# A change to a kernel

A Trainium2 kernel in raw Bass. Each change is traced through the code before it is run; then its result is given, and at the end why.

## The inputs

The reference program's inputs, by name, type and shape:

~~~text
x: float32 [6250, 128]
src: int32 [206250]
dst: int32 [206250]
edge_weight: float32 [206250]
L0_gnn_W: float32 [128, 128]
L0_gnn_W_gate: float32 [128, 1]
L0_gnn_b_gate: float32 [1]
L1_gnn_W: float32 [128, 128]
L1_gnn_b: float32 [128]
L2_gnn_W_msg: float32 [256, 128]
L2_gnn_b_msg: float32 [128]
L2_gnn_W_upd: float32 [256, 128]
L2_gnn_b_upd: float32 [128]
L3_gnn_hyperedge_weight: float32 [6250]
L3_gnn_W: float32 [128, 128]
L3_gnn_b: float32 [128]
L3_gnn_gamma: float32 [128]
L3_gnn_beta: float32 [128]
~~~

## The kernel

This version passes the check below. Parts that the changes do not touch are left out, as marked.

~~~python
from contextlib import ExitStack
import concourse.bass as bass
import numpy as np
from concourse import mybir
from concourse.bass import IndirectOffsetOnAxis
F32, I32, BF16, F16 = mybir.dt.float32, mybir.dt.int32, mybir.dt.bfloat16, mybir.dt.float16
ALU = mybir.AluOpType
ACT = mybir.ActivationFunctionType
AX = mybir.AxisListType
P = 128
NODES, EDGES = 6250, 206250
TILES = -(-NODES // P)
LAST = NODES - (TILES - 1) * P
WD = 2
WCOLS = WD * TILES
GROUPS = 25
# ... lines 17 to 21 left out
WEIGHTS = 2
HOT_SLOTS = 3
ALIGN = 16
SAMPLES = 102
RUN = ALIGN * SAMPLES
ROWS = P * SAMPLES
BLOCKS = P // ALIGN
FILLED = EDGES // RUN
NO_NODE = 16384
FITS = P // ALIGN - 1
LOW = 2048.0
TOGETHER = 4
# ... lines 34 to 39 stand in the diff
THREE = -(-TILES // 3)
PARTS = 2 * P + 2
EPS = 1e-5
SLOTS = 6
LAP = 2 * SLOTS
W_UP, H_UP = 256.0, 64.0
W_MAX, W0_MAX = 2.0, 4.0
SET = 7
FOURS = -(-TILES // 4)
HALVES = 2 * TILE_HOTS
FULL = TILES + TILES % 2
# ... lines 51 to 54 left out
TURN_UNITS = (2, 4, 6, 8, 9, 11, 13, 15)
TURNS = len(TURN_UNITS)
TURN_FIRST = TILES - TURNS
BY_DMA = (HALF_TILES[0], range(HALF_TILES[1].start, TURN_FIRST))
HOMES = (((0, 1), (2, 3)), ((4, 5), (0, 2)), ((1, 3), (4, 0)), ((5, 2), (1, 4)), ((3, 0), (5, 1)), ((2, 4), (3, 5)))
KEYS = 2 * P
# ... lines 61 to 80 left out
    part, at_ = divmod(2 * r, TURNS)
# ... lines 82 to 103 left out
def batch(m):
    return range(m * BATCH, min(m * BATCH + BATCH, GROUPS))
# ... lines 106 to 111 left out
class Chain:
    def __init__(self, eng, sem, start=0):
        self.eng, self.sem, self.start, self.n = eng, sem, start, 0
    def __call__(self, ins):
        self.n += 1
        ins.then_inc(self.sem, 1)
        self.eng.wait_ge(self.sem, self.start + self.n)
    def mark(self, ins):
        self.n += 1
        ins.then_inc(self.sem, 1)
        return self.start + self.n
    def wait(self, n):
        self.eng.wait_ge(self.sem, n)
def gnn_kernel(nc, x, src, dst, edge_weight, w0, wg0, bg0, w1, b1, wm, bm, wu, bu, hyper, w3, b3, gamma, beta, out):
    ctx = ExitStack()
    with ctx:
        sems = {}
        def s(name):
            if name not in sems:
                sems[name] = ctx.enter_context(nc.semaphore(name))
            return sems[name]
        place = [16512]
        def at(name, shape, dt, offset):
            size = int(np.prod(shape[1:])) * ESIZE[dt]
            return nc.alloc_sbuf_tensor_at(name, shape, dt, offset=offset), offset + -(-size // 32) * 32
        def keep(name, shape, dt):
            t, place[0] = at(name, shape, dt, place[0])
            return t
# ... lines 140 to 146 stand in the diff
        X = keep("X", [P, TILES, P], F32)
        ident = keep("ident", [P, P], F32)
        minus16 = keep("minus16", [P, P], F16)
        ident16 = keep("ident16", [P, P], F16)
        w0g = keep("w0g", [P, P + 1], F32)
# ... lines 152 to 159 left out
        stats = keep("stats", [P, TILES, 6], F32)
# ... lines 161 to 173 left out
        iota_c, o = at("iota_c", [P, TILES, WD, 2], F16, o)
        base1 = o
        hot_r, o = at("hot_r", [P, HOT_SLOTS, PAIRS, P, 2], F16, o)
        hot_c, o = at("hot_c", [P, HOT_SLOTS, PAIRS, 1 + WEIGHTS, WCOLS, 2], F16, o)
        stage, o = at("stage", [P, 2, PARTED, P], F16, o)
        wt_at = o
        wt, o = at("wt", [P, 6, WEIGHTS, len(HALF_TILES[1]), P], F16, o)
        g_in, o = at("g_in", [P, 4, 2 * P], F16, o)
# ... lines 182 to 191 stand in the diff
        wraw, r = at("wraw", [P, 7, P], F32, r)
        io_b, r = at("io_b", [P, P, 2], BF16, r)
        before, r = at("before", [P, P], F32, r)
        ones, r = at("ones", [P, P], F32, r)
        diff, r = at("diff", [P, P], I32, r)
        hrows, r = at("hrows", [P, P], F32, r)
# ... lines 198 to 215 stand in the diff
        hist, o = at("hist", [P, GROUPS], F32, o)
        tot, o = at("tot", [P, 3, GROUPS], F32, o)
        bad, o = at("bad", [P, 8], F32, o)
        first, o = at("first", [P, GROUPS], I32, o)
        basei, o = at("basei", [P, GROUPS], I32, o)
        basef, o = at("basef", [P, GROUPS], F32, o)
        gates, o = at("gates", [P, 3 * THREE], F32, o)
        pad_rows, o = at("pad_rows", [1, 2, PADDED - EDGES], I32, o)
# ... lines 224 to 227 left out
        a_turned, _ = at("a_turned", [P, SLOTS // 2, TILES, 2, P], F16, o)
# ... lines 229 to 241 left out
        acc, g = at("acc", [P, TILES, WIDE], F32, base0 + 60 * 1024)
        assert base0 + 60 * 1024 >= base0 + 32000 + TILES * P * 4 and g <= base0 + 2 * TILES * PARTS * 2 + SLOTS * FULL * P * 2
        rows_all, g = at("rows_all", [P, TILES, WIDE], F32, g)
# ... lines 245 to 254 left out
        OT, _ = at("OT", [P, TILES, P], F32, base0)
        ybig, _ = at("ybig", [P, 3, 4, P], F32, o2 - 2 * SET * P * 4)
        ps = ctx.enter_context(nc.psum_tensor("ps", [P, 8, 512], F32))
# ... lines 258 to 282 left out
        def _(sp):
            def run_in(to, of, over, done, nth):
                tail = P - P // 4
                sp.dma_start(to[0:tail, 0:RUN + over], bass.AP(of.tensor, 0, [[RUN, tail], [1, RUN + over]])).then_inc(s(done), 16)
                sp.wait_ge(s("run_pads"), nth)
                sp.dma_start(to[tail:FILLED, 0:RUN + over], bass.AP(of.tensor, tail * RUN, [[RUN, FILLED - tail], [1, RUN + over]])).then_inc(s(done), 16)
                sp.dma_start(to[FILLED:FILLED + 1, 0:EDGES - FILLED * RUN], vec(of[FILLED * RUN:EDGES])).then_inc(s(done), 16)
# ... lines 290 to 339 stand in the diff
                        sp.wait_ge(s(f"meta_in{n}"), 16)
                    for a, b in ((dst, dst_pad), (src, src_pad), (edge_weight.bitcast(I32), w_pad)):
                        sp.dma_start(b[0:EDGES].rearrange("(a b) -> a b", a=15), a.rearrange("(a b) -> a b", a=15)).then_inc(s("pad_in"), 16)
# ... lines 343 to 349 left out
                sp.wait_ge(s("g_stored"), 16 * SET)
                sp.wait_ge(s("meta_stored"), 32 * (BATCHES + 1))
                def hand_on(j, k, c):
                    b, pair = c % 2, pair_of(k, c)
                    if b:
                        sp.wait_ge(s("hot_ready"), j * TILE_HOTS + TILE_HOTS)
                        to = (c // 2 + 2) % 2
# ... lines 357 to 362 left out
                    def turn(a, done, turned):
                        part = slice(a * P, (a + 1) * P)
                        sp.wait_ge(s(done), (j + 1) * HALVES)
                        sp.dma_start(g_in[:, c % 4, part], slab(g_dram, j)[:, part]).then_inc(s(f"g_loaded{b}"), 16)
                        for half, tiles in enumerate(BY_DMA):
                            first = FULL + a * TILES + tiles.start
# ... lines 369 to 374 left out
                for a in range(WEIGHTS):
                    first = FULL + a * TILES + TURN_FIRST
# ... lines 377 to 423 left out
            for n in range(FOURS - 1):
                sp.wait_ge(s("x_out"), n + 1)
                sp.dma_start(out[n * 4 * P:(n + 1) * 4 * P].rearrange("(i p) f -> p i f", p=P), X[:, lot_tiles(n), :]).then_inc(s("out_stored"), 16)
            sp.wait_ge(s("x_out"), FOURS)
            sp.dma_start(out[(TILES - 1) * P:NODES], X[0:LAST, TILES - 1, :]).then_inc(s("out_stored"), 16)
            sp.wait_ge(s("out_stored"), 16 * FOURS)
        @block.gpsimd
        def _(pool):
            g = nc.gpsimd
            g.iota(io_b[:], pattern=[[1, P], [0, 2]], base=0, channel_multiplier=0, allow_small_or_imprecise_dtypes=True).then_inc(s("iotas"), 1)
            g.iota(diff[:], pattern=[[1, P]], base=0, channel_multiplier=-1).then_inc(s("iotas"), 1)
            g.iota(basei[:], pattern=[[-TILES * WD * P, GROUPS]], base=0, channel_multiplier=-TILES * WD).then_inc(s("iotas"), 1)
            g.memset(X[:, TILES - 1, :], 0.0).then_inc(s("x_zero"), 1)
            g.memset(hrows[:], 0.0).then_inc(s("x_zero"), 1)
            g.memset(cols[:, 5:6], EPS).then_inc(s("eps"), 1)
            g.memset(cols[:, 6:7], EPS / (LOW * LOW)).then_inc(s("eps"), 1)
            g.memset(pad_rows[0:1, 0, :], 0).then_inc(s("pads"), 1)
            g.memset(pad_rows[0:1, 1, :], NO_NODE).then_inc(s("pads"), 1)
            g.iota(iota_r[:], pattern=[[1, P], [0, 2]], base=0, channel_multiplier=0, allow_small_or_imprecise_dtypes=True).then_inc(s("iotas"), 1)
# ... lines 443 to 478 stand in the diff
                    pool.wait_ge(s("g_table"), 16 * (ph + 1))
                    with pool.Fori(0, CHUNKS):
                        pool.wait_ge(s("g_pick"), 1)
                        pool.sem_clear(s("g_pick"))
                        g.indirect_dma_start(out=picked[:], out_offset=None, in_=h_dram,
                                             in_offset=IndirectOffsetOnAxis(ap=pick[:, 0:1], axis=0)).then_inc(s(f"g_picked{ph}"), 16)
            branch(pool, layers)
        @block.tensor
        def _(pe):
            mm, tr = nc.tensor.matmul, nc.tensor.transpose
            pe.wait_ge(s("hot_samples"), 1)
# ... lines 490 to 504 stand in the diff
            mm(ps[:, 1, 2 * P:3 * P], wraw[:, 6], wraw[:, 3], start=True, stop=True).then_inc(s("w_ps"), 1)
            for j in range(TILES + 1):
# ... lines 507 to 511 left out
                if j >= 1:
                    t, lot = j - 1, (j - 1) // 3
                    pe.wait_ge(s("h0_copied"), t + 1)
# ... lines 515 to 521 stand in the diff
                with pe.Fori(0, CHUNKS) as c:
                    with pe.Fori(0, TILES) as j:
                        pe.wait_ge(s("g_hot"), (c + ph * CHUNKS) * TILES + j + 1)
                        mm(ps[:, 0, 0:WIDE], one_hot[:], picked[:], start=True, stop=True).then_inc(s("g_mm"), 1)
            def layers(general):
                def sum_some(n, cp, g, both=True):
# ... lines 528 to 531 left out
                    for i in tiles:
                        o = ps[:, 6 + e, (i - tiles.start) * P:(i - tiles.start + 1) * P]
                        for b in range(1 + both):
# ... lines 535 to 538 left out
                            last = mm(o, at_[:, 1], g_in[:, c % 4, 0:P], start=False, stop=True, skip_group_check=True)
# ... lines 540 to 543 left out
                def half_windows(j, b, c, u):
# ... lines 545 to 551 left out
                    if u in TURN_UNITS and later(j, 1):
                        part, first, _ = turned_block(TURN_UNITS.index(u))
                        pe.wait_ge(s("lo_done" if part else "hi_done"), j * HALVES)
                        for x in range(2):
                            last = tr(turn_room(bank + x), stage[:, 1 - b, FULL + part * TILES + first + x], ident16[:])
# ... lines 557 to 599 left out
                for ph in (1, 2, 3, 4):
# ... lines 601 to 611 left out
                    def step(j, k, c, ph=ph, moving=moving):
# ... lines 613 to 636 left out
                        if ph != 3 and on(j, 2):
# ... lines 638 to 642 left out
                            if ph == 1:
                                last = mm(o[:, 0:P], aggt[:, d % SLOTS, 0], w1t[:], start=True, stop=True)
                            elif ph == 2:
                                mm(o[:, 0:P], aggt[:, d % SLOTS, 0], w_s[:], start=True, stop=True)
                                last = mm(o[:, 0:2 * P], aggt[:, d % SLOTS, 1], w_h[:].rearrange("p a f -> p (a f)"), start=False, stop=True, skip_group_check=True)
                            else:
                                last = mm(o[:, 0:P], w3s[:], aggt[:, d % SLOTS, 0], start=True, stop=True)
# ... lines 650 to 658 left out
            for n in range(FOURS):
# ... lines 660 to 663 left out
                for i in range(tiles.stop - tiles.start):
                    last = tr(ps[:, 4 + n % 4, i * P:(i + 1) * P], ybig[:, n % 3, i], ident[:])
                last.then_inc(s("y_turned"), 1)
        @block.vector
        def _(dve):
            v = nc.vector
            tail = P - P // 4
            v.memset(dst_run[tail:P], NO_NODE).then_inc(s("run_pads"), 1)
            v.memset(w_run[tail:P], 0.0).then_inc(s("run_pads"), 1)
            v.memset(src_run[tail:P], 0).then_inc(s("run_pads"), 1)
            dve.wait_ge(s("iotas"), 3)
            v.tensor_scalar(ident[:], diff[:], 0, None, ALU.is_equal)
            v.tensor_scalar(minus16[:], diff[:], 0, -1.0, ALU.is_equal, ALU.mult)
            v.tensor_scalar(ident16[:], diff[:], 0, None, ALU.is_equal)
            v.tensor_scalar(before[:], diff[:], 0, None, ALU.is_gt)
            v.tensor_copy(basef[:], basei[:])
            v.memset(ones[:], 1.0).then_inc(s("consts"), 1)
            dve.wait_ge(s("consts"), 1)
            ch = Chain(dve, s("dve"))
            dve.wait_ge(s("dst_in"), 48)
            runs = dst_run[:, 0:RUN].rearrange("p (n a) -> p n a", a=ALIGN)[:, :, 0]
            v.tensor_scalar(smp[:, 0], runs, 1, P - 1, ALU.logical_shift_right, ALU.bitwise_and)
            ch(v.tensor_scalar(smp[:, 1], runs, 8, None, ALU.logical_shift_right))
            ch(v.tensor_copy(smpf[:], smp[:]))
            sample = lambda a, n: smpf[:, a].rearrange("p (f b) -> p f b", b=2).unsqueeze(2).to_broadcast([P, SAMPLES // 2, n, 2])
# ... lines 689 to 697 stand in the diff
                v.tensor_tensor(t49[:, 0], half(1), half(4), ALU.add)
                v.tensor_tensor(t49[:, 1], half(1), half(4), ALU.subtract)
                c(v.tensor_tensor(t49[:, 2], half(2), half(5), ALU.add))
                v.tensor_tensor(t49[:, 1], t49[:, 1], t49[:, 1], ALU.mult)
                c(v.tensor_scalar(t49[:, 2], t49[:, 2], 1.0 / P, EPS, ALU.mult, ALU.add))
                v.scalar_tensor_tensor(t49[:, 1], t49[:, 1], 0.25, t49[:, 2], ALU.mult, ALU.add).then_inc(s("var"), 1)
# ... lines 704 to 733 stand in the diff
            dve.wait_ge(s("w_ps"), 2)
            v.tensor_copy(w_s[:], ps[:, 1, 0:P])
            v.tensor_copy(w_h[:, 1], ps[:, 1, P:2 * P])
# ... lines 737 to 793 stand in the diff
            def degrees(c, scale=1.0):
                c(v.tensor_copy(indeg[:], extra[:, :, 0]))
                v.tensor_scalar(t49[:, 0], indeg[:], 1.0, None, ALU.max)
                c(v.tensor_scalar(t49[:, 1], indeg[:], 0.0, None, ALU.is_gt))
                c(v.reciprocal(t49[:, 2], t49[:, 0]))
                c(v.scalar_tensor_tensor(binv[:], t49[:, 2], scale, t49[:, 1], ALU.mult, ALU.mult))
            def general_sum(ph):
                to, of = (0, 1) if ph in (0, 4) else (1, 0)
                v.memset(acc[:], 0.0).then_inc(s("g_free"), 1)
# ... lines 803 to 820 left out
            def layers(general):
# ... lines 822 to 839 left out
                def add_some(n, g):
# ... lines 841 to 845 left out
                    v.scalar_tensor_tensor(xs, ps[:, 6 + e, 0:len(tiles) * P], 1.0 / (W_UP * H_UP), xs, ALU.mult, ALU.add).then_inc(s("added"), 1)
# ... lines 847 to 853 left out
                def row_stats(g):
                    dve.wait_ge(s("added"), SUMS * (GROUPS - 1) + g + 1)
                    for i in summed(g):
# ... lines 857 to 868 stand in the diff
                    dve.wait_ge(s("g_parts"), SET)
                    v.tensor_scalar(w_h[:], w_h[:], 1.0 / LOW, None, ALU.mult)
                    tiles_loop(dve, build, 0)
                    for g in range(SUMS - 2, SUMS):
                        add_some(GROUPS - 3, g)
                    for n in (GROUPS - 2, GROUPS - 1):
# ... lines 875 to 879 left out
                def split():
                    for c in range(SET):
                        dve.wait_ge(s("split_h"), c + 1)
                        tiles = slice(c * SET, (c + 1) * SET)
                        v.tensor_scalar(Ha[:, tiles, 0:P], hbig[:, c % 2], 1.0 / LOW, None, ALU.mult).then_inc(s("split_hi"), 1)
                        dve.wait_ge(s("split_hi"), c + 1)
                        v.scalar_tensor_tensor(Ha[:, tiles, P:2 * P], Ha[:, tiles, 0:P], -LOW, hbig[:, c % 2], ALU.mult, ALU.add).then_inc(s("h_ready1"), 1)
                def next_rows(ph, j, c):
                    at_ = lambda n: (j - n, (c - n) % SLOTS)
                    part = lambda to, t, a, z: to[:, t, a:z] if isinstance(t, int) else to[:, bass.ds(t, 1), a:z].rearrange("p a f -> p (a f)")
                    col = lambda to, t: to[:, t:t + 1] if isinstance(t, int) else to[:, bass.ds(t, 1)]
                    to = Hb if ph == 1 else Ha
# ... lines 892 to 901 left out
                    if on(j, 5):
                        t, z = at_(5)
                        dve.wait_ge(s("new_high"), t + 1 + (ph - 1) * TILES)
                        v.scalar_tensor_tensor(part(to, t, P, 2 * P), part(to, t, 0, P), -LOW, hnew[:, z, 0], ALU.mult, ALU.add).then_inc(s(f"h_ready{ph + 1}"), 1)
# ... lines 906 to 908 left out
                    if on(j, 4):
# ... lines 910 to 912 left out
                        v.scalar_tensor_tensor(col(nmr, t), mvs[:, z, 0:1], -1.0, col(rstd, t), ALU.mult, ALU.mult).then_inc(s("row_norm"), 1)
                e = Chain(dve, s("g_after")) if general else None
                for ph in (1, 2, 3, 4):
                    if ph == 1 or (general and ph < 4):
                        v.memset(t49[:], 0.0).then_inc(s("stats"), 1)
                        dve.wait_ge(s("stats"), ph + 1)
# ... lines 919 to 927 stand in the diff
                            dve.wait_ge(s("meta_in1"), 16 * (GROUPS // 2 + 1))
                            v.memset(Ha[:, :, 2 * P:2 * P + 1], 1.0)
                            v.memset(Ha[:, :, 2 * P + 1:PARTS], 0.0)
                            split()
                            c1 = Chain(dve, s("dve_b"))
                            c1(v.tensor_copy(Hb[:, :, 2 * P], hyp[:]))
                            c1(v.tensor_tensor(t49[:, 0], hyp[:], Hb[:, :, 2 * P], ALU.subtract))
                            c1(v.tensor_scalar(Hb[:, :, 2 * P + 1], t49[:, 0], LOW, None, ALU.mult))
                    if general:
# ... lines 937 to 940 left out
                        if ph == 3:
                            v.tensor_copy(rows_all[:, :, P], hyp[:])
                            v.tensor_tensor(rows_all[:, :, 0:P], acc[:, :, 0:P], binv[:].unsqueeze(2).to_broadcast([P, TILES, P]), ALU.mult).then_inc(s("g_rows_all"), 1)
# ... lines 944 to 950 left out
                    def step(j, k, c, ph=ph):
# ... lines 952 to 989 left out
                        if ph in (1, 2) and on(j, 2):
# ... lines 991 to 993 left out
                            if ph == 1:
                                v.tensor_tensor(row(X, t), row(X, t), o[:, 0:P], ALU.add).then_inc(s("upd_done1"), 1)
                                dve.wait_ge(s("upd_done1"), t + 1)
                                last = v.tensor_tensor(row(X, t), row(X, t), b1s[:], ALU.add)
                            else:
# ... lines 999 to 1004 left out
                                last = v.tensor_tensor(row(X, t), row(X, t), bus[:], ALU.add)
                            if general:
                                last.then_inc(s(f"dve_g{ph}"), 1)
                                dve.wait_ge(s(f"dve_g{ph}"), t + 1)
                                v.bn_stats(row(stats, t), row(X, t))
                            else:
                                last.then_inc(s("x_new"), 1)
# ... lines 1012 to 1014 left out
                        if ph == 4 and c % 2 and later(j, 5):
                            n = k * (SLOTS // 2) + (c - 5) // 2
                            dve.wait_ge(s("upd_done4"), j - 3)
                            pair = OT[:, 2 * n:2 * n + 2] if isinstance(n, int) else OT[:, bass.ds(n * 2, 2)]
# ... lines 1019 to 1025 stand in the diff
            for n in (GROUPS - 2, GROUPS - 1):
                last = v.bn_stats(stats[:, n], flat[:, 2 * n * P:min(2 * (n + 1) * P, NODES)])
            c2 = Chain(dve, s("dve_f"))
            c2(last)
            c2(v.bn_aggr(fin[:, 0:2], stats[:, 0:GROUPS].rearrange("p n s -> p (n s)")))
            v.tensor_scalar(fin[:, 2:3], fin[:, 1:2], EPS, None, ALU.add).then_inc(s("bvar"), 1)
# ... lines 1032 to 1035 left out
            v.tensor_tensor(fin[:, 7:8], cols[:, 3:4], fin[:, 6:7], ALU.subtract).then_inc(s("batch"), 1)
            for n in range(FOURS):
# ... lines 1038 to 1040 left out
                v.tensor_tensor(xs, xs, ps[:, 4 + n % 4, 0:(tiles.stop - tiles.start) * P], ALU.add).then_inc(s("x_out"), 1)
        @block.scalar
        def _(act):
            a = nc.scalar
            def std(ph, scale=1.0):
                act.wait_ge(s("var"), ph + 1)
                a.activation(t49[:, 1], t49[:, 1], ACT.Sqrt, scale=scale).then_inc(s("std"), 1)
                act.wait_ge(s("normed"), ph + 1)
            def relu_row(to, j):
                col = lambda t: t[:, j:j + 1] if isinstance(j, int) else t[:, bass.ds(j, 1)]
                return a.activation(to, row(X, j), ACT.Relu, bias=col(nmr), scale=col(rstd))
            for to, of in ((w0g[:, 0:P], w0), (w0g[:, P:P + 1], wg0), (w3s[:], w3), (w_h[:, 0], wu[0:P]),
                           (wraw[:, 0], w1), (wraw[:, 1], wm[0:P]), (wraw[:, 2], wm[P:2 * P]), (wraw[:, 3], wu[P:2 * P]),
                           (b1s[:], spread(b1, P)), (bus[:], spread(bu, P)), (cols[:, 4:5], spread(bg0, 1)),
                           (cols[:, 0:1], bm.rearrange("(a b) -> a b", b=1)), (cols[:, 1:2], b3.rearrange("(a b) -> a b", b=1)),
                           (cols[:, 2:3], gamma.rearrange("(a b) -> a b", b=1)), (cols[:, 3:4], beta.rearrange("(a b) -> a b", b=1))):
                act.dma_start(to, of).then_inc(s("weights_in"), 16)
# ... lines 1058 to 1065 stand in the diff
                if j < TILES:
                    if j >= SLOTS:
                        act.wait_ge(s("h0_turned"), j - (SLOTS - 1))
                    relu_row(hs0[:, j % SLOTS], j).then_inc(s("h0_row"), 1)
                if j >= 6:
                    t, lot = j - 6, (j - 6) // 3
                    if t % 3 == 0:
                        act.wait_ge(s("gated"), lot + 1)
                    o = ps[:, LOT_BANKS[lot % 3], (t % 3) * (P + 1):(t % 3 + 1) * (P + 1)]
                    a.activation(H0[:, t], o[:, 0:P], ACT.Copy, scale=gates[:, t:t + 1]).then_inc(s("h0_done"), 1)
                lot, part = divmod(j - 5, 3)
                if lot in range(THREE) and part == 0:
                    n = min(3, TILES - 3 * lot)
                    act.wait_ge(s("h0_mm"), 3 * lot + n)
                    o = ps[:, LOT_BANKS[lot % 3], 0:n * (P + 1)].rearrange("p (t f) -> p t f", t=n)
                    a.activation(gates[:, 3 * lot:3 * lot + n], o[:, :, P], ACT.Sigmoid, bias=cols[:, 4:5]).then_inc(s("gated"), 1)
# ... lines 1082 to 1197 left out
~~~

## The check

Each version is built for the chip and then run in the instruction-level simulator with its race detector on. The run must end, and the outputs must be finite and agree with the reference within bounds. A version can fail by a data race, a semaphore race, a deadlock, NaN or inf, wrong values, a read of memory that it has not written, or a refusal by the build. The simulator fills memory that was never written with NaN and refuses most reads of bytes that still belong to an earlier tile.

## Change 1, to the kernel above

~~~diff
--- before.py
+++ after.py
@@ -34,6 +34,9 @@
 WIDE = P + 2
 CHUNKS = -(-EDGES // P)
 PADDED = CHUNKS * P
+PLANES = 4
+RECORD = 5 * ALIGN // 2
+X_PARTS = (range(0, 13), range(13, 25), range(25, 37), range(37, TILES))
 BATCH = 5
 BATCHES = -(-GROUPS // BATCH)
 LOT_BANKS = (3, 6, 7)
@@ -140,7 +143,7 @@
         src_pad = nc.dram_tensor("src_pad", (PADDED,), I32).ap()
         dst_pad = nc.dram_tensor("dst_pad", (PADDED,), I32).ap()
         w_pad = nc.dram_tensor("w_pad", (PADDED,), I32).ap()
-        table = nc.dram_tensor("edge_table", (ROWS, 3 * ALIGN), I32).ap()
+        table = nc.dram_tensor("edge_table", (ROWS, RECORD), I32).ap()
         groups = nc.dram_tensor("edge_groups", (GROUPS + 1, P, GROUP_WORDS), F16).ap()
         by_source = nc.dram_tensor("counts_by_source", (FULL // 2, P, TILES, 2, P), F16).ap()
         g_dram = nc.dram_tensor("gated_parts", (TILES, P, 2 * P), F16).ap()
@@ -182,10 +185,10 @@
         assert o <= nc.sbuf_usable_end, o
         H0, o = at("H0", [P, TILES, P], F32, base1)
         assert o <= base0 + 60 * 1024
-        tab, r = at("tab", [P, SAMPLES, 3, ALIGN], I32, o)
+        tab, r = at("tab", [P, SAMPLES, RECORD], I32, o)
         hot_b, r = at("hot_b", [P, SAMPLES // 2, P, 2], BF16, r)
         hot_g, r = at("hot_g", [P, SAMPLES // 2, GROUPS, 2], BF16, r)
-        rec, _ = at("rec", [P, GROUPS, BLOCKS, 3, ALIGN], I32, o)
+        rec, _ = at("rec", [P, GROUPS, BLOCKS, RECORD], I32, o)
         assert _ <= r
         hs0, r = at("hs0", [P, SLOTS, P], F32, r)
         hts0, r = at("hts0", [P, SLOTS, P], F32, r)
@@ -198,18 +201,14 @@
         dst_run, r = at("dst_run", [P, RUN + 1], I32, r)
         assert r <= wt_at, (r, wt_at)
         G, o = at("G", [P, TILES, 2, P], F16, wt_at)
-        keys_b, o = at("keys_b", [P, 2, BATCH, KEYS], F16, o)
         weights_b, o = at("weights_b", [P, 2, BATCH, WEIGHTS * P], F16, o)
-        pre, r = at("pre", [P, BATCH, 2, P], F16, o)
-        pre_w, r = at("pre_w", [P, WEIGHTS, BATCH, P], F16, r)
-        turned_w, r = at("turned_w", [P, WEIGHTS, BATCH * P], F16, r)
-        code, r = at("code", [P, BATCH, P], F32, r)
+        src_low, _ = at("src_low", [P, RUN], I32, o)
+        pre, o = at("pre", [P, 2, BATCH, PLANES, P], F16, o)
+        src_high, _ = at("src_high", [P, RUN], I32, o)
+        turned, o = at("turned", [P, 2, BATCH, PLANES, P], F16, o)
         w_run, o = at("w_run", [P, RUN], F32, o)
         src_run, o = at("src_run", [P, RUN], I32, o)
-        assert r <= o
-        viol, _ = at("viol", [P, RUN], BF16, o)
-        ri, o = at("ri", [P, 2, BATCH, P], I32, o)
-        assert _ <= o
+        viol, o = at("viol", [P, RUN], BF16, o)
         smp, o = at("smp", [P, 2, SAMPLES], I32, o)
         smpf, o = at("smpf", [P, 2, SAMPLES], BF16, o)
         w_lim, o = at("w_lim", [P, 4], F32, o)
@@ -290,50 +289,49 @@
             run_in(dst_run, dst, 1, "dst_in", 1)
             run_in(w_run, edge_weight, 0, "w_in", 2)
             run_in(src_run, src, 0, "src_in", 3)
-            sp.dma_start(X[:, 0:TILES - 1, :], x[0:(TILES - 1) * P].rearrange("(i p) f -> p i f", p=P)).then_inc(s("x_in"), 16)
+            for c, part in enumerate(X_PARTS):
+                a, z = part.start, min(part.stop, TILES - 1)
+                sp.dma_start(X[:, a:z, :], x[a * P:z * P].rearrange("(i p) f -> p i f", p=P)).then_inc(s(f"x_in{c}"), 16)
             sp.wait_ge(s("x_zero"), 1)
-            sp.dma_start(X[0:LAST, TILES - 1, :], x[(TILES - 1) * P:NODES]).then_inc(s("x_in"), 16)
-            sp.wait_ge(s("tab_keys"), 1)
-            sp.wait_ge(s("tab_src"), 1)
-            sp.dma_start(table.rearrange("(p n) a -> p (n a)", p=P), tab[:].rearrange("p n a b -> p (n a b)")).then_inc(s("table_in"), 16)
+            sp.dma_start(X[0:LAST, TILES - 1, :], x[(TILES - 1) * P:NODES]).then_inc(s(f"x_in{len(X_PARTS) - 1}"), 16)
             def store_groups(m):
                 lot = batch(m)
                 sp.wait_ge(s("meta_w"), m + 1)
-                sp.wait_ge(s("keys_in"), 16 * (m + 1))
                 to = groups[lot.start:lot.stop].rearrange("n e x -> e n x")
-                sp.dma_start(to[:, :, 0:KEYS], keys_b[:, m % 2]).then_inc(s("meta_stored"), 16)
+                sp.dma_start(to[:, :, 0:KEYS], turned[:, m % 2, :, 0:2].rearrange("e n a q -> e n (a q)")).then_inc(s("meta_stored"), 16)
                 sp.dma_start(to[:, :, KEYS:], weights_b[:, m % 2]).then_inc(s("meta_stored"), 16)
             def turn_keys(m):
                 sp.wait_ge(s("pre"), m + 1)
                 if m >= 2:
                     sp.wait_ge(s("meta_stored"), 32 * (m - 1))
-                sp.dma_start_transpose(keys_b[:, m % 2].rearrange("e n (a x) -> e (n a) x", a=2),
-                                       pre[:].rearrange("q n a e -> q (n a e)")).then_inc(s("keys_in"), 16)
-                if m:
-                    store_groups(m - 1)
-                sp.dma_start_transpose(turned_w[:].rearrange("e a (n q) -> e (a n) q", q=P),
-                                       pre_w[:].rearrange("q a n e -> q (a n e)")).then_inc(s("weights_turned"), 16)
+                sp.dma_start_transpose(turned[:, m % 2].rearrange("e n a q -> e (n a) q"),
+                                       pre[:, m % 2].rearrange("q n a e -> q (n a e)")).then_inc(s(f"keys_in{m % 2}"), 16)
             def store_gated(c):
                 sp.wait_ge(s("g_parts"), c + 1)
                 tiles = slice(c * SET, (c + 1) * SET)
                 sp.dma_start(g_dram[tiles].rearrange("i p n -> p i n"), G[:, tiles].rearrange("p i a f -> p i (a f)")).then_inc(s("g_stored"), 16)
-            for m in range(3):
-                turn_keys(m)
+            turn_keys(0)
+            turn_keys(1)
+            store_groups(0)
             sp.wait_ge(s("meta_stored"), 32)
             for n in range(2):
                 sp.dma_start(meta[:, n], groups[n]).then_inc(s(f"meta_in{n}"), 16)
+            turn_keys(2)
+            store_groups(1)
             store_gated(0)
+            store_gated(1)
             turn_keys(3)
-            store_gated(1)
-            store_gated(2)
+            store_groups(2)
+            for c in range(2, 5):
+                store_gated(c)
             turn_keys(4)
-            for c in range(3, SET - 1):
-                store_gated(c)
-            store_groups(BATCHES - 1)
+            store_groups(3)
+            store_gated(5)
+            store_groups(4)
             spare = (BATCHES - 1) % 2
-            sp.dma_start(groups[GROUPS, :, 0:KEYS], keys_b[:, spare, 0]).then_inc(s("meta_stored"), 16)
+            sp.dma_start(groups[GROUPS, :, 0:KEYS], turned[:, spare, 0, 0:2].rearrange("e a q -> e (a q)")).then_inc(s("meta_stored"), 16)
             sp.dma_start(groups[GROUPS, :, KEYS:], weights_b[:, spare, 0]).then_inc(s("meta_stored"), 16)
-            store_gated(SET - 1)
+            store_gated(6)
             def layers(general):
                 if general:
                     for n in range(2):
@@ -443,36 +441,43 @@
             g.iota(iota_c[:], pattern=[[1, TILES], [TILES, WD], [0, 2]], base=0, channel_multiplier=0, allow_small_or_imprecise_dtypes=True).then_inc(s("iotas"), 1)
             pool.wait_ge(s("first_ready"), 1)
             pool.wait_ge(s("table_in"), 16)
-            for n in range(GROUPS):
-                g.indirect_dma_start(out=rec[:, n].rearrange("p k a b -> p (k a b)"), out_offset=None, in_=table,
-                                     in_offset=IndirectOffsetOnAxis(ap=first[:, n:n + 1], axis=0)).then_inc(s(f"rec_in{n // BATCH}"), 16)
+            def gather(m):
+                for n in batch(m):
+                    g.indirect_dma_start(out=rec[:, n].rearrange("p k a -> p (k a)"), out_offset=None, in_=table,
+                                         in_offset=IndirectOffsetOnAxis(ap=first[:, n:n + 1], axis=0)).then_inc(s(f"rec_in{m}"), 16)
             def interleave(m):
-                pool.wait_ge(s("weights_turned"), 16 * (m + 1))
+                pool.wait_ge(s(f"keys_in{m % 2}"), 16 * (m // 2 + 1))
                 if m >= 2:
                     pool.wait_ge(s("meta_stored"), 32 * (m - 1))
                 to = weights_b[:, m % 2].rearrange("p n (q a b) -> p a n q b", q=P // 2, b=2)
                 for a in range(WEIGHTS):
-                    last = g.tensor_copy(to[:, a], turned_w[:, a].rearrange("p (n q b) -> p n q b", n=BATCH, b=2))
+                    last = g.tensor_copy(to[:, a], turned[:, m % 2, :, 2 + a].rearrange("p n (q b) -> p n q b", b=2))
                 last.then_inc(s("meta_w"), 1)
             def high_parts(c):
                 pool.wait_ge(s("h0_done"), (c + 1) * SET)
                 g.tensor_copy(G[:, c * SET:(c + 1) * SET, 0], H0[:, c * SET:(c + 1) * SET]).then_inc(s("g_high"), 1)
+            gather(0)
+            gather(1)
+            high_parts(0)
+            gather(2)
             interleave(0)
+            high_parts(1)
+            high_parts(2)
+            gather(3)
             interleave(1)
-            high_parts(0)
-            high_parts(1)
+            high_parts(3)
+            gather(4)
             interleave(2)
-            high_parts(2)
+            high_parts(4)
+            high_parts(5)
             interleave(3)
-            high_parts(3)
-            high_parts(4)
+            high_parts(6)
             interleave(4)
-            high_parts(5)
-            high_parts(6)
             def layers(general):
                 if not general:
                     return
-                pool.wait_ge(s("keys_in"), 16 * BATCHES)
+                for b in range(2):
+                    pool.wait_ge(s(f"keys_in{b}"), 16 * ((BATCHES + 1 - b) // 2))
                 g.iota(gio[:], pattern=[[1, P]], base=0, channel_multiplier=0, allow_small_or_imprecise_dtypes=True)
                 g.iota(shift[:], pattern=[[-P, TILES]], base=0, channel_multiplier=0, allow_small_or_imprecise_dtypes=True).then_inc(s("g_iotas"), 1)
                 for ph in range(5):
@@ -490,15 +495,15 @@
             for f in range(SAMPLES):
                 last = mm(ps[:, 2, 0:GROUPS], hot_b[:, f // 2, :, f % 2], hot_g[:, f // 2, :, f % 2], start=f == 0, stop=f == SAMPLES - 1)
             last.then_inc(s("hist_ps"), 1)
+            pe.wait_ge(s("consts"), 1)
+            pe.wait_ge(s("hist"), 1)
+            mm(ps[:, 3, 0:GROUPS], before[:], hist[:], start=True, stop=True)
+            mm(ps[:, 3, 32:32 + GROUPS], ones[:], hist[:], start=True, stop=True).then_inc(s("hist_ps"), 1)
             pe.wait_ge(s("weights_in"), 16 * 17)
-            pe.wait_ge(s("consts"), 1)
             tr(ps[:, 0, 0:P], wraw[:, 0], ident[:])
             tr(ps[:, 0, P:2 * P], wraw[:, 1], ident[:])
             tr(ps[:, 0, 3 * P:4 * P], hrows[:], ident[:])
             tr(ps[:, 0, 2 * P:3 * P], wraw[:, 2], ident[:]).then_inc(s("w_ps"), 1)
-            pe.wait_ge(s("hist"), 1)
-            mm(ps[:, 3, 0:GROUPS], before[:], hist[:], start=True, stop=True)
-            mm(ps[:, 3, 32:32 + GROUPS], ones[:], hist[:], start=True, stop=True).then_inc(s("hist_ps"), 1)
             pe.wait_ge(s("w_t"), 1)
             mm(ps[:, 1, 0:P], wraw[:, 4], wraw[:, 3], start=True, stop=True)
             mm(ps[:, 1, P:2 * P], wraw[:, 5], wraw[:, 3], start=True, stop=True)
@@ -515,7 +520,7 @@
                     if lot >= 3 and t % 3 == 0:
                         pe.wait_ge(s("h0_done"), (lot - 2) * 3)
                     mm(ps[:, LOT_BANKS[lot % 3], (t % 3) * (P + 1):(t % 3 + 1) * (P + 1)], hts0[:, t % SLOTS], w0g[:], start=True, stop=True).then_inc(s("h0_mm"), 1)
-                if j == 7:
+                if j == 24:
                     pe.wait_ge(s("bad"), 1)
                     mm(ps[:, 0, 0:1], ones[:], bad[:, 7:8], start=True, stop=True).then_inc(s("bad_ps"), 1)
             def general_sum(ph):
@@ -689,9 +694,12 @@
             v.tensor_tensor(hot_g[:], io_b[:, 0:GROUPS].unsqueeze(1).to_broadcast([P, SAMPLES // 2, GROUPS, 2]), sample(1, GROUPS), ALU.is_equal)
             v.tensor_tensor(hot_b[:], io_b[:].unsqueeze(1).to_broadcast([P, SAMPLES // 2, P, 2]), sample(0, P), ALU.is_equal).then_inc(s("hot_samples"), 1)
             blocks = lambda t: t.rearrange("p (n b) -> p n b", b=ALIGN)
-            v.tensor_copy(tab[:, :, 1], blocks(dst_run[:, 0:RUN]))
-            dve.wait_ge(s("w_in"), 48)
-            v.tensor_copy(tab[:, :, 2].bitcast(F32), blocks(w_run[:])).then_inc(s("tab_keys"), 1)
+            dve.wait_ge(s("src_in"), 48)
+            v.tensor_scalar(src_low[:], src_run[:], P - 1, None, ALU.bitwise_and).then_inc(s("src_low"), 1)
+            ch(v.tensor_scalar(src_high[:], src_run[:], 7, None, ALU.logical_shift_right))
+            v.scalar_tensor_tensor(tab[:, :, 24:40].bitcast(F32), blocks(dst_run[:, 0:RUN]), float(TILES), blocks(src_high[:]), ALU.mult, ALU.add)
+            dve.wait_ge(s("tab_high"), 1)
+            v.scalar_tensor_tensor(tab[:, :, 16:24].bitcast(F16), blocks(w_run[:]), W_UP, tab[:, :, 8:16].bitcast(F16), ALU.mult, ALU.subtract).then_inc(s("tab_filled"), 1)
             def norm(ph):
                 c = Chain(dve, s("norm"), ph * 3)
                 half = lambda a: stats[:, :, a]
@@ -704,30 +712,27 @@
                 dve.wait_ge(s("std"), ph + 1)
                 c(v.reciprocal(rstd[:], t49[:, 1]))
                 v.scalar_tensor_tensor(nmr[:], t49[:, 0], -0.5, rstd[:], ALU.mult, ALU.mult).then_inc(s("normed"), 1)
-            v.tensor_tensor(viol[:], dst_run[:, 0:RUN], dst_run[:, 1:RUN + 1], ALU.is_gt)
-            v.tensor_reduce(w_lim[:, 0:1], w_run[:], AX.X, ALU.max)
-            ch(v.tensor_reduce(w_lim[:, 1:2], w_run[:], AX.X, ALU.min))
-            v.tensor_reduce(bad[:, 0:1], viol[:], AX.X, ALU.max)
-            dve.wait_ge(s("x_in"), 32)
-            for j in range(TILES):
-                last = v.bn_stats(stats[:, j], X[:, j])
-            last.then_inc(s("stats"), 1)
             dve.wait_ge(s("hist_ps"), 1)
             v.tensor_copy(hist[:], ps[:, 2, 0:GROUPS]).then_inc(s("hist"), 1)
+            dve.wait_ge(s("hist_ps"), 2)
+            ch(v.tensor_copy(tot[:, 0], ps[:, 3, 32:32 + GROUPS]))
+            ch(v.tensor_tensor_scan(tot[:, 1], ones[:, 0:GROUPS], tot[:, 0], 0.0, ALU.mult, ALU.add))
+            ch(v.tensor_tensor(tot[:, 2], tot[:, 1], tot[:, 0], ALU.subtract))
+            ch(v.tensor_tensor(tot[:, 1], tot[:, 2], ps[:, 3, 0:GROUPS], ALU.add))
+            v.tensor_scalar(first[:], tot[:, 1], -1.0, 0.0, ALU.add, ALU.max).then_inc(s("first_ready"), 1)
+            for c, part in enumerate(X_PARTS):
+                dve.wait_ge(s(f"x_in{c}"), 32 if c == len(X_PARTS) - 1 else 16)
+                for j in part:
+                    last = v.bn_stats(stats[:, j], X[:, j])
+            last.then_inc(s("stats"), 1)
             dve.wait_ge(s("weights_in"), 16 * 17)
             v.tensor_scalar(wraw[:, 6], ones[:], cols[:, 0:1], None, ALU.mult)
             dve.wait_ge(s("w_ps"), 1)
             v.tensor_copy(w1t[:], ps[:, 0, 0:P])
             v.tensor_copy(hyp[:], ps[:, 0, 3 * P:3 * P + TILES])
             v.tensor_copy(wraw[:, 4:6].rearrange("p a f -> p (a f)"), ps[:, 0, P:3 * P]).then_inc(s("w_t"), 1)
-            dve.wait_ge(s("hist_ps"), 2)
             v.tensor_reduce(w_lim[:, 2:3], w0g[:, 0:P], AX.X, ALU.max)
-            ch(v.tensor_copy(tot[:, 0], ps[:, 3, 32:32 + GROUPS]))
-            v.tensor_reduce(w_lim[:, 3:4], w0g[:, 0:P], AX.X, ALU.min)
-            ch(v.tensor_tensor_scan(tot[:, 1], ones[:, 0:GROUPS], tot[:, 0], 0.0, ALU.mult, ALU.add))
-            ch(v.tensor_tensor(tot[:, 2], tot[:, 1], tot[:, 0], ALU.subtract))
-            ch(v.tensor_tensor(tot[:, 1], tot[:, 2], ps[:, 3, 0:GROUPS], ALU.add))
-            v.tensor_scalar(first[:], tot[:, 1], -1.0, 0.0, ALU.add, ALU.max).then_inc(s("first_ready"), 1)
+            ch(v.tensor_reduce(w_lim[:, 3:4], w0g[:, 0:P], AX.X, ALU.min))
             dve.wait_ge(s("stats"), 1)
             norm(0)
             v.tensor_scalar(w0g[:, 0:P], w0g[:, 0:P], H_UP, None, ALU.mult)
@@ -737,57 +742,57 @@
             v.tensor_copy(bmu[:], ps[:, 1, 2 * P:3 * P])
             done = {}
             def limits(j):
-                if j == 1:
+                if j == 2:
+                    done["order"] = ch.mark(v.tensor_tensor(viol[:], dst_run[:, 0:RUN], dst_run[:, 1:RUN + 1], ALU.is_gt))
+                if j == 4:
+                    v.tensor_reduce(w_lim[:, 0:1], w_run[:], AX.X, ALU.max)
+                if j == 6:
+                    v.tensor_reduce(w_lim[:, 1:2], w_run[:], AX.X, ALU.min)
+                if j == 8:
+                    ch.wait(done["order"])
+                    v.tensor_reduce(bad[:, 0:1], viol[:], AX.X, ALU.max)
                     done["limits"] = ch.mark(v.tensor_reduce(bad[:, 6:7], hist[:], AX.X, ALU.max))
-                if j == 3:
+                if j == 14:
                     ch.wait(done["limits"])
                     v.tensor_scalar(bad[:, 1:2], bad[:, 6:7], float(FITS), None, ALU.is_gt)
                     v.tensor_scalar(bad[:, 2:3], w_lim[:, 0:1], W_MAX, None, ALU.is_gt)
                     v.tensor_scalar(bad[:, 3:4], w_lim[:, 1:2], -W_MAX, None, ALU.is_lt)
                     v.tensor_scalar(bad[:, 4:5], w_lim[:, 2:3], W0_MAX, None, ALU.is_gt)
                     done["tests"] = ch.mark(v.tensor_scalar(bad[:, 5:6], w_lim[:, 3:4], -W0_MAX, None, ALU.is_lt))
-                if j == 5:
+                if j == 16:
                     ch.wait(done["tests"])
                     v.tensor_reduce(bad[:, 7:8], bad[:, 0:6], AX.X, ALU.add).then_inc(s("bad"), 1)
-                if j == 10:
+                if j == 28:
                     dve.wait_ge(s("bad_ps"), 1)
                     v.tensor_copy(flag[:], ps[:, 0, 0:1]).then_inc(s("flag"), 1)
             def edge_keys(m, at_step):
                 lot, n = batch(m), len(batch(m))
-                field = lambda a: rec[:, lot.start:lot.stop, :, a]
-                four = lambda t: t.rearrange("p n (k b) -> p n k b", b=ALIGN)
+                plane = lambda a: rec[:, lot.start:lot.stop, :, a * 8:(a + 1) * 8].bitcast(F16)
+                to = lambda a: pre[:, m % 2, 0:n, a].rearrange("p n (k b) -> p n k b", b=ALIGN)
                 if at_step == 0:
                     dve.wait_ge(s(f"rec_in{m}"), 16 * n)
-                    v.tensor_scalar(four(ri[:, 0, 0:n]), field(0), P - 1, None, ALU.bitwise_and)
-                    done["src"] = ch.mark(v.tensor_scalar(four(ri[:, 1, 0:n]), field(0), 7, None, ALU.logical_shift_right))
+                    if m >= 2:
+                        dve.wait_ge(s(f"keys_in{m % 2}"), 16 * (m // 2))
+                    v.tensor_copy(to(0), plane(0))
+                    v.tensor_copy(to(2), plane(1))
                 if at_step == 1:
-                    ch.wait(done["src"])
-                    if m:
-                        dve.wait_ge(s("keys_in"), 16 * m)
-                    v.tensor_copy(pre[:, 0:n, 0], ri[:, 0, 0:n])
-                    done["codes"] = ch.mark(v.scalar_tensor_tensor(four(code[:, 0:n]), field(1), float(TILES), four(ri[:, 1, 0:n]), ALU.mult, ALU.add))
-                if at_step == 2:
-                    ch.wait(done["codes"])
-                    v.tensor_tensor(code[:, 0:n], code[:, 0:n], basef[:, lot.start:lot.stop].unsqueeze(2).to_broadcast([P, n, P]), ALU.add)
-                    if m:
-                        dve.wait_ge(s("weights_turned"), 16 * m)
-                    done["high"] = ch.mark(v.tensor_scalar(four(pre_w[:, 0]), field(2).bitcast(F32), W_UP, None, ALU.mult))
-                if at_step == 3:
-                    ch.wait(done["high"])
-                    v.scalar_tensor_tensor(four(pre_w[:, 1]), field(2).bitcast(F32), W_UP, four(pre_w[:, 0]), ALU.mult, ALU.subtract)
-                    v.tensor_scalar(pre[:, 0:n, 1], code[:, 0:n], -1.0, 255.0, ALU.max, ALU.min).then_inc(s("pre"), 1)
-            for j in range(TILES + SET + 3):
+                    v.tensor_copy(to(3), plane(2))
+                    v.tensor_tensor(to(1), rec[:, lot.start:lot.stop, :, 24:40].bitcast(F32),
+                                    basef[:, lot.start:lot.stop].unsqueeze(2).unsqueeze(3).to_broadcast([P, n, BLOCKS, ALIGN]), ALU.add).then_inc(s("pre"), 1)
+            keys_at = (10, 20, 33, 45, 57)
+            low_at = (19, 31, 32, 43, 51, 55, 59)
+            for j in range(max(keys_at[-1] + 1, low_at[-1]) + 1):
                 if j < TILES:
                     dve.wait_ge(s("h0_turned"), j + 1)
                     if j >= SLOTS:
                         dve.wait_ge(s("h0_mm"), j - (SLOTS - 1))
                     v.tensor_copy(hts0[:, j % SLOTS], ps[:, 4 + j % 2, 0:P]).then_inc(s("h0_copied"), 1)
                 limits(j)
-                m, at_step = divmod(j - 8, 8)
-                if m in range(BATCHES):
-                    edge_keys(m, at_step)
+                for m in range(BATCHES):
+                    if j - keys_at[m] in (0, 1):
+                        edge_keys(m, j - keys_at[m])
                 for c in range(SET):
-                    if j == max(30 + 3 * c, SET * c + SET + 8):
+                    if j == low_at[c]:
                         dve.wait_ge(s("g_high"), c + 1)
                         v.tensor_tensor(G[:, c * SET:(c + 1) * SET, 1], H0[:, c * SET:(c + 1) * SET], G[:, c * SET:(c + 1) * SET, 0], ALU.subtract).then_inc(s("g_parts"), 1)
             dve.wait_ge(s("iotas"), 5)
@@ -857,12 +862,12 @@
                         v.bn_stats(stats[:, i], X[:, i])
                 if general:
                     dve.wait_ge(s("g_iotas"), 1)
-                    v.memset(rows_all[:], 0.0).then_inc(s("g_zero"), 1)
-                    dve.wait_ge(s("g_zero"), 1)
+                    v.memset(rows_all[:], 0.0).then_inc(s("g_prep"), 1)
+                    dve.wait_ge(s("g_prep"), 1)
                     v.tensor_scalar(rows_all[:, :, 0:P], H0[:], 1.0 / H_UP, None, ALU.mult).then_inc(s("g_rows_all"), 1)
                     general_sum(0)
-                    v.tensor_tensor(X[:], X[:], acc[:, :, 0:P], ALU.add).then_inc(s("g_x"), 1)
-                    dve.wait_ge(s("g_x"), 1)
+                    v.tensor_tensor(X[:], X[:], acc[:, :, 0:P], ALU.add).then_inc(s("g_prep"), 1)
+                    dve.wait_ge(s("g_prep"), 2)
                     for j in range(TILES):
                         v.bn_stats(stats[:, j], X[:, j])
                 else:
@@ -919,9 +924,9 @@
                         norm(ph)
                         if general:
                             if ph == 1:
-                                v.memset(rows_all[:, :, P:P + 1], 1.0).then_inc(s("g_ones"), 1)
+                                v.memset(rows_all[:, :, P:P + 1], 1.0).then_inc(s("g_prep"), 1)
                             dve.wait_ge(s("g_h"), TILES * ph)
-                            dve.wait_ge(s("g_ones"), 1)
+                            dve.wait_ge(s("g_prep"), 3)
                             v.memset(small[:, 0, 6:7], 0.0).then_inc(s("g_rows_all"), 1)
                         else:
                             counts_stored(dve)
@@ -1019,7 +1024,7 @@
                             v.bn_stats(row(stats, n), pair.rearrange("p i n -> p (i n)"))
                     tiles_loop(dve, step, 2 if general or ph > 2 else 5)
                     if ph == 1 and not general:
-                        degrees(Chain(dve, s("dve_deg")), LOW)
+                        degrees(Chain(dve, s("dve_b"), c1.n), LOW)
             branch(dve, layers)
             dve.wait_ge(s("upd_done4"), TILES)
             flat = OT[:].rearrange("p i n -> p (i n)")
@@ -1058,8 +1063,12 @@
             act.wait_ge(s("x_zero"), 2)
             act.dma_start(hrows[0:TILES - 1, :], hyper[0:(TILES - 1) * P].rearrange("(i p) -> i p", p=P)).then_inc(s("weights_in"), 16)
             act.dma_start(hrows[TILES - 1:TILES, 0:LAST], vec(hyper[(TILES - 1) * P:NODES])).then_inc(s("weights_in"), 16)
-            act.wait_ge(s("src_in"), 48)
-            a.copy(tab[:, :, 0], src_run[:].rearrange("p (n b) -> p n b", b=ALIGN)).then_inc(s("tab_src"), 1)
+            act.wait_ge(s("w_in"), 48)
+            a.activation(tab[:, :, 8:16].bitcast(F16), w_run[:].rearrange("p (n b) -> p n b", b=ALIGN), ACT.Copy, scale=W_UP).then_inc(s("tab_high"), 1)
+            act.wait_ge(s("src_low"), 1)
+            a.copy(tab[:, :, 0:8].bitcast(F16), src_low[:].rearrange("p (n b) -> p n b", b=ALIGN)).then_inc(s("tab_filled"), 1)
+            act.wait_ge(s("tab_filled"), 2)
+            act.dma_start(table.rearrange("(p n) a -> p (n a)", p=P), tab[:].rearrange("p n a -> p (n a)")).then_inc(s("table_in"), 16)
             std(0)
             act.wait_ge(s("eps"), 2)
             for j in range(TILES + 6):
~~~

### Trace

1. Hunks in order.
- Constants PLANES=4, RECORD=40 and X_PARTS are added.
- The DRAM `table` row shrinks from 48 to 40 words.
- `tab` and `rec` shrink. `keys_b`, `pre_w`, `turned_w`, `code` and `ri` go; `pre` and `turned` become two-slot four-plane F16 buffers; `src_low` and `src_high` alias them; `viol` gets its own bytes.
- SP: X is loaded in parts on `x_in0..3`, one transpose serves each batch on `keys_in0/1`, and the stores are reordered.
- Pool: gathers go through `gather(m)`, interleaved with `interleave` and `high_parts`.
- PE: the histogram matmuls in bank 3 move earlier; the `bad` matmul moves to j==24.
- DVE: the table is packed (codes, low weights), `first` comes earlier, `limits` and `edge_keys` are rescheduled, and the clamp is gone.
- General path: `g_prep` replaces three semaphores. `degrees` continues `dve_b`.
- ACT: packs high weights and low source bits, then stores the table.

2. Space. `tab` is 102*40*4 = 16320 bytes and `hot_b` is 26112, while `rec` is 25*8*160 = 32000, so `assert _ <= r` holds. `pre` and `turned` are 10240 each; `src_low` and `src_high` are 6528 each and fit inside. From `weights_b` to `viol` the region is 5120+10240+10240+6528+6528+3264 = 41920 bytes, against 28416 before. With G (25088) that makes 67008, plus about 3 KiB of small buffers. The bounding assertions and the `HALF_TILES` length are left out, so the total cannot be formed.

3. Table packing. Can an alias be overwritten early? `src_low` is read by the ACT copy that increments `tab_filled`. ACT waits `tab_filled` 2, stores the table, and Pool waits `table_in` before gathering. DVE writes `pre` only after `rec_in0`, so that alias is ordered. `src_high` is read by DVE before its `tab_filled` increment, and `turned` is written after `pre`. The DVE read of `w_run` follows `tab_high`, which ACT issues after `w_in` 48. The two `tab_filled` increments come from different engines, but the wait needs both. The DVE code write precedes the signalling DVE operation, and the planes 0:8, 8:16, 16:24 and 24:40 are disjoint.

4. Could DVE and ACT block each other? DVE issues `src_low` before it waits `tab_high`. ACT issues `tab_high` before it waits `src_low`. There is no cycle, and `src_in` depends only on `run_pads` 3, issued first by DVE.

5. Histogram. PE waits `hist`, writes bank 3 and makes `hist_ps` 2; DVE waits 2 before reading bank 3. Lot 0 of H0 enters bank 3 only after `h0_copied`, later in DVE's stream. Gathers overwrite `hot_b` only after `first_ready`, which follows the sampling matmuls. X part 3 has two DMAs and the wait is 32; the others have one and wait 16.

6. Limits. `order` is marked at j=2 and waited at j=8; `limits` is waited at 14 and `tests` at 16. PE waits `bad` at j=24, beyond what DVE needs for j=16. DVE waits `bad_ps` at 28, after PE iteration 24 can run. No cycle forms.

7. Key slots. Batch 0 copies at j=10 and signals `pre` 1 at 11. Batch 2 at j=33 waits `keys_in0` 16. Batch 4 at j=57 waits `keys_in0` 32, the finish of batch 2, and batch 3 waits `keys_in1` 16. Can store increments be confused? `turn_keys(2)` waits `meta_stored` 32 with only batch 0 stores issued, `turn_keys(3)` waits 64 with only 0 and 1, and `turn_keys(4)` waits 96 with only 0 to 2. Pool's equal waits cannot be met by a later store, because SP has passed the same wait first.

8. Deadlock, middle and last trips. DVE j=43 wants `g_high` 4. Pool needs `keys_in1` 16 (`pre` 2, j=21) and `h0_done` 28, both reachable. At j=51, `interleave(2)` needs `keys_in0` 32: SP has `pre` 3 from j=34 and batch 0 stored. At j=59, `interleave(3)` needs `keys_in1` 32 from `turn_keys(3)`, whose `pre` 4 came at j=46 and whose stored gates 0 and 1 came at 19 and 31. The loop ends at j=59 inclusive, so all seven G parts and five key batches are made.

9. Values. Weight planes hold F16 of 256*w and its remainder, as before. Codes `dst * 49 + src_high` reach 802816 for NO_NODE, exact in fp32. What happens when they narrow? The old line was `v.tensor_scalar(pre[:, 0:n, 1], code[:, 0:n], -1.0, 255.0, ALU.max, ALU.min)`. The new one is `v.tensor_tensor(to(1), ... ALU.add)` straight into F16. The input edges end at 206250 of 208896 places; partition 126 holds 618 edges and then NO_NODE.

10. Are the pads gathered? Group 24 covers destinations from 6144. Partition 52 holds 6248 and 6249, the last nodes, and partitions 53 to 127 start near the end of the edges. Each reads eight rows of 16, so pads are read. For partition 127 `basef` is -(24*12544 + 127*98) = -313502, and 802816 - 313502 = 489314. The largest finite F16 is 65504, so the sum becomes infinity at batch 4, unless the conversion saturates. The Trainium skill does not say.

11. Would that infinity harm the numbers? A comparison with `iota_c`, 0 to 97, would give zero just as 255 did, and rounding of codes above 2048 cannot enter that range. The comparison lines are left out. The harm is therefore a non-finite value on the way rather than a wrong sum.

12. General path. `g_prep` goes 1, 2, 3, each from DVE with its wait; the wait for 3 follows the ones memset. `degrees` starts at `c1.n` = 3 on `dve_b`, in the non-general branch where `c1` exists.

13. Weighing. Synchronisation, slots and indices close. The open fault is the removed clamp: on every schedule the padded edges of group 24 give codes near 489 thousand that are written as F16. The forecast is infinity on the way at `edge_keys(4, 1)`. If the check tolerates an infinity that only feeds comparisons, the version would pass; the riskiest reuse would then be `turned`, closed by `sp.wait_ge(s("meta_stored"), 32 * (m - 1))`.

Verdict before the run: it produces NaN or inf (chance of passing: 45 in 100).

### Result

The version produced NaN or inf.

~~~text
NonfiniteError: pre_98 has 8904 nonfinite elements, 2.71728515625%
~~~

## Trying a fix

Step 10 found it. The 2.717 percent makes 8904 a share of 327680 elements, one slot of `pre`. Partitions 53 to 127 of group 24 hold 118 pads each, 8850; the other 54 fit partition 52. The removed clamp must return before the F16 write.

~~~diff
--- before.py
+++ after.py
@@ -776,8 +776,10 @@
                     v.tensor_copy(to(0), plane(0))
                     v.tensor_copy(to(2), plane(1))
+                    codes = rec[:, lot.start:lot.stop, :, 24:40].bitcast(F32)
+                    done["codes"] = ch.mark(v.tensor_tensor(codes, codes, basef[:, lot.start:lot.stop].unsqueeze(2).unsqueeze(3).to_broadcast([P, n, BLOCKS, ALIGN]), ALU.add))
                 if at_step == 1:
                     v.tensor_copy(to(3), plane(2))
-                    v.tensor_tensor(to(1), rec[:, lot.start:lot.stop, :, 24:40].bitcast(F32),
-                                    basef[:, lot.start:lot.stop].unsqueeze(2).unsqueeze(3).to_broadcast([P, n, BLOCKS, ALIGN]), ALU.add).then_inc(s("pre"), 1)
+                    ch.wait(done["codes"])
+                    v.tensor_scalar(to(1), rec[:, lot.start:lot.stop, :, 24:40].bitcast(F32), -1.0, 255.0, ALU.max, ALU.min).then_inc(s("pre"), 1)
             keys_at = (10, 20, 33, 45, 57)
             low_at = (19, 31, 32, 43, 51, 55, 59)
~~~

The sum now stays in fp32, in the bytes of `rec` that only this batch reads, and each code is held to -1 to 255 before it narrows to F16. No space is added. The new mark on `dve` is waited one step later, and no mark of `limits` falls between. The main risk is a later fault behind batch 4 that the infinity hid, in the stores or the layers, since the first run stopped there. Chance of passing: 77 in 100.

The patched version passed the check.

The run confirms that the sum, bounded in fp32 before it narrows, was the one fault this check met; the patched version was not run on a chip. The patch cures it: every code, sentinel or far below range, reaches F16 between -1 and 255. It gives up the change's single operation from record to `pre`: each batch again has an add, a wait on `dve` and a clamp. The printed lines show no second place to mend.

## Why change 1 failed

The rule that decides the case is arithmetic on the output dtype: for this check to accept it, a value that is written as F16 and later read as F16 by a DMA, as the DMA transpose reads `pre`, must lie within F16's finite range, up to 65504 in magnitude. It comes from the refusal in the message and from the code's own numbers. Before the change, `code` held the sum in fp32 and `-1.0, 255.0, ALU.max, ALU.min` bounded it on the way into `pre`.

Whether a chip is harmed is open: an equality test against 0 to 97 would reject infinity, but the comparison lines are left out.

The trace in hindsight. Steps 9 and 10 decided it, and they hold. A recount agrees on the 41920 and 28416 bytes, the `meta_stored` waits 32, 64 and 96, `keys_in0` 32, the last trip j=59 and the `g_prep` values.

The first run settles two doubts: the simulator does not saturate this conversion, and its check does not tolerate the infinity, even if it would only feed a comparison. Step 11's harmlessness rested on left-out comparison lines, and step 2's total on left-out assertions. The patched version builds without new space, so the space fits. The trace named no second fault, and the pass showed none.

To carry over. When a rewrite drops a clamp before a narrowing write, put the sentinel or padding value through the new arithmetic for every group that can read it, here the last, and compare the magnitude with the largest finite value of the output dtype.
